# A change to a kernel

A Trainium2 kernel in Tile. Each change is traced through the code before it is run; then its result is given, and at the end why.

## The inputs

The reference program's inputs, by name, type and shape:

~~~text
x: float32 [8, 2048, 64]
adj: float32 [2048, 2048]
L0_gnn_H: float32 [2048, 64]
L0_gnn_W: float32 [64, 64]
L0_gnn_W_ind: float32 [64, 64]
L0_gnn_a_node: float32 [64]
L0_gnn_a_gn: float32 [64]
L0_gnn_a_ge: float32 [64]
L0_gnn_fcW: float32 [64, 128]
L0_gnn_fcb: float32 [128]
L0_gnn_av: float32 [128]
L1_gnn_W: float32 [64, 64]
L2_gnn_node_embeddings: float32 [2048, 16]
L2_gnn_weights_pool: float32 [16, 4, 64, 64]
L2_gnn_bias_pool: float32 [16, 64]
L3_gnn_intervention_value: float32 [1, 64]
L3_gnn_W1: float32 [64, 128]
L3_gnn_b1: float32 [64]
L3_gnn_W2: float32 [64, 64]
L3_gnn_b2: float32 [64]
~~~

## The kernel

This version passes the check below. Parts that the changes do not touch are left out, as marked.

~~~python
from contextlib import ExitStack
import concourse.bass as bass
import concourse.tile as tile
from concourse import mybir
from concourse.masks import make_identity, make_upper_triangular
from concourse._compat import with_exitstack
F32 = mybir.dt.float32
F32R = mybir.dt.float32r
BF16 = mybir.dt.bfloat16
I32 = mybir.dt.int32
U32 = mybir.dt.uint32
U8 = mybir.dt.uint8
# ... lines 13 to 15 left out
PSUM = bass.MemoryType.PSUM
DRAM = bass.MemoryType.DRAM
# ... lines 18 to 20 left out
BINS = 16
# ... lines 22 to 54 left out
):
    nc = tc.nc
    B, N, F = x.shape
    E = h_ne.shape[1]
    D = emb.shape[1]
    P = 128
    NT = N // P
    NP = B // 2
    C = 512
    NCH = N // C
    JT = C // P
    BF = B * F
    assert 2 * F == P and 2 * E == P and fc_w.shape[1] == P and B == 8 and N % C == 0 and BF == C
    const = ctx.enter_context(tc.tile_pool(name="const", bufs=1))
    dram = ctx.enter_context(tc.tile_pool(name="dram", bufs=1, space=DRAM))
    adj_pool = ctx.enter_context(tc.tile_pool(name="adj", bufs=1, side="right"))
    def cols(c, n=C):
        return slice(c * n, (c + 1) * n)
    turn = [0]
    def evacuate(dst, src):
        turn[0] ^= 1
        if turn[0]:
            nc.scalar.copy(dst, src)
        else:
            nc.vector.tensor_copy(dst, src)
    def on_diagonal(pool, w, name):
        t = pool.tile([P, P], F32, name=name)
        nc.vector.memset(t, 0.0)
        for b in range(2):
            nc.sync.dma_start(t[b * F:(b + 1) * F, b * F:(b + 1) * F], w)
        return t
    def column(pool, v, name, times):
        n = v.shape[0]
        t = pool.tile([P, 1], F32, name=name)
        for i in range(times):
            nc.sync.dma_start(t[i * n:(i + 1) * n, :], v.rearrange("(n o) -> n o", o=1))
        return t
    def to_rows(psum, tag, bufs, tiles):
        t = psum.tile([P, C], F32, tag=tag, name=tag, bufs=bufs)
        for j, a in enumerate(tiles):
            nc.tensor.transpose(t[:, cols(j, P)], a, ident)
        return t
    def layernorm(pool, r, dst, groups=2 * JT):
        mean = pool.tile([P, groups], F32, tag="ln_m", name="ln_m", bufs=2)
        nc.vector.tensor_reduce(mean, r, AX.X, ALU.add)
        xc = pool.tile([P, groups, F], F32, tag="ln_c", name="ln_c", bufs=1)
        nc.vector.scalar_tensor_tensor(
            xc, mean[:, :, None].to_broadcast([P, groups, F]), -1.0 / F, r,
            op0=ALU.mult, op1=ALU.add,
        )
        nc.scalar.activation(r, xc, AF.Square)
        var = pool.tile([P, groups], F32, tag="ln_v", name="ln_v", bufs=2)
        nc.vector.tensor_reduce(var, r, AX.X, ALU.add)
        vare = pool.tile([P, groups], F32, tag="ln_e", name="ln_e", bufs=2)
        nc.vector.tensor_scalar(vare, var, 1.0 / F, EPS, op0=ALU.mult, op1=ALU.add)
        rstd = pool.tile([P, groups], F32, tag="ln_r", name="ln_r", bufs=2)
        nc.gpsimd.tensor_tensor(rstd, vare, neg_half[:, :groups], ALU.pow)
        nc.vector.tensor_tensor(dst, xc, rstd[:, :, None].to_broadcast([P, groups, F]), ALU.mult)
    def grouped(a):
        return a.rearrange("p t (b f) -> p (t b) f", f=F)
    def split(pool, src, tag, bufs, shape):
        hi = pool.tile(shape, F32R, tag=f"{tag}h", name=f"{tag}h", bufs=bufs)
        lo = pool.tile(shape, F32R, tag=f"{tag}l", name=f"{tag}l", bufs=bufs)
        nc.scalar.copy(hi, src)
        nc.vector.tensor_tensor(lo, src, hi, ALU.subtract)
        return hi, lo
    def mm(*args, **kw):
        tc.keep_in_program_order(nc.tensor.matmul(*args, **kw))
    def transpose(dst, src):
        tc.keep_in_program_order(nc.tensor.transpose(dst, src, ident))
    ident = const.tile([P, P], F32, name="ident")
    make_identity(nc, ident)
    ident_r = const.tile([P, P], F32R, name="ident_r")
    nc.vector.tensor_copy(ident_r, ident)
# ... lines 129 to 134 left out
    dinv = const.tile([P, NT], F32, name="dinv")
    rank4 = const.tile([P, NP, NT], U32, name="rank4")
    wrong = const.tile([P, 6], F32, name="wrong")
    nc.vector.memset(wrong, 0.0)
    hy_scope = ExitStack()
    hy = hy_scope.enter_context(tc.tile_pool(name="hy", bufs=1))
    tab2 = hy.tile([P, C], F32R, name="tab2")
    ts2 = hy.tile([P, 16], F32R, name="ts2")
    order = hy.tile([P, NT], U32, name="order")
    tri2 = hy.tile([P, P], BF16, name="tri2")
    nc.vector.memset(tri2, 0.0)
# ... lines 146 to 151 stand in the diff
    adj = [adj_pool.tile([P, N], F32R, name=f"adj{t}") for t in range(NT)]
    with tc.tile_pool(name="pa", bufs=1) as pa, tc.tile_pool(name="pa_ps", bufs=1, space=PSUM) as pps:
        m_n = pa.tile([P, NT, E], F32, name="m_n")
        nc.sync.dma_start(m_n, h_ne.rearrange("(t p) e -> p t e", p=P))
        bd66 = pa.tile([P, 2, F + 2], F32, name="bd66")
# ... lines 157 to 163 left out
        for i, v in enumerate((a_node, a_gn)):
            nc.sync.dma_start(a2[:, i:i + 1], v.rearrange("(n o) -> n o", o=1))
        fcb_col = column(pa, fc_b, "fcb_col", 1)
        av_col = column(pa, av, "av_col", 1)
        fcz = pa.tile([P, 2, P], F32, name="fcz")
        nc.vector.memset(fcz, 0.0)
        for b in range(2):
            nc.sync.dma_start(fcz[b * F:(b + 1) * F, b, :], fc_w)
        age = pa.tile([E, F], F32, name="age")
        nc.sync.dma_start(age, bass.AP(tensor=a_ge.tensor, offset=a_ge.offset, ap=[[0, E], [1, F]]))
        xt = {}
        for t in range(NT):
            xt[t] = pa.tile([P, NP, P], F32, tag="xt", name=f"xt{t}", bufs=4)
# ... lines 177 to 180 left out
        for b in range(2):
            s = slice(b * F, (b + 1) * F)
# ... lines 183 to 199 left out
        gt = pa.tile(bins, F32, name="gt")
        nc.vector.tensor_tensor(gt, deg[:, :, None].to_broadcast(bins), i16, ALU.is_gt)
        gts = pa.tile([P, BINS], F32, name="gts")
        nc.vector.tensor_reduce(gts, gt.rearrange("p t b -> p b t"), AX.X, ALU.add)
        gtb = pa.tile([P, BINS], BF16, name="gtb")
        nc.vector.tensor_copy(gtb, gts)
# ... lines 206 to 220 left out
        nc.vector.tensor_tensor(gt, oh, pr, ALU.mult)
        rank = pa.tile([P, NT], F32, name="rank")
        nc.vector.tensor_reduce(rank, gt, AX.X, ALU.add)
        for p in range(NP):
            nc.vector.tensor_scalar(rank4[:, p, :], rank, float(NP), float(p), op0=ALU.mult, op1=ALU.add)
# ... lines 226 to 235 left out
        wide = [P, NT, NT]
# ... lines 237 to 251 left out
        po = pps.tile([P, 2, NT], F32, tag="sm", name="po", bufs=2)
# ... lines 253 to 339 left out
        for b in range(2):
            pf = pps.tile([P, NP, E], F32, tag="sm", name="pf", bufs=2)
# ... lines 342 to 365 left out
    def load_x(dst, p, c):
        for b in range(2):
            eng = nc.sync if b == 0 else nc.scalar
            eng.dma_start(
                dst[:, :, b * F:(b + 1) * F],
                x[2 * p + b, c * C:(c + 1) * C, :].rearrange("(t p) f -> p t f", p=P),
            )
    def product(pool, psum, chunk, plus_identity=False):
        u = [psum.tile([P, C], F32, tag=f"u{c}", name=f"u{c}", bufs=1) for c in range(NCH)]
        for k in range(NCH):
            both = split(pool, chunk(k), "v", 2, [P, JT, P])
            for j in range(JT):
                t = k * JT + j
                for i, half in enumerate(both):
                    for c in range(NCH):
                        own = plus_identity and k == c
                        ends = t == NT - 1 and i == 1
                        nc.tensor.matmul(
                            u[c], lhsT=half[:, j, :], rhs=adj[t][:, cols(c)],
                            start=t == 0 and i == 0, stop=ends and not own,
                        )
                        if own:
                            nc.tensor.matmul(
                                u[c][:, cols(j, P)], lhsT=half[:, j, :], rhs=ident_r,
                                start=False, stop=ends,
                            )
        return u
    with ExitStack() as pb_scope:
        pb = pb_scope.enter_context(tc.tile_pool(name="pb", bufs=1))
        pps = pb_scope.enter_context(tc.tile_pool(name="pb_ps", bufs=1, space=PSUM))
        inv_row = pb.tile([P, N], F32, name="inv_row")
        def products():
# ... lines 398 to 402 left out
            part = {}
# ... lines 404 to 416 left out
            for p in range(NP):
                for g in range(2):
                    own = (2 * g, 2 * g + 1)
                    u = {c: pps.tile([P, C], F32, tag=f"u{c}", name=f"u{c}", bufs=1) for c in own}
                    for t in range(NT):
# ... lines 422 to 434 left out
                            pdc = pps.tile([P, NT], F32, tag="mm", name="pdc", bufs=3)
# ... lines 436 to 444 left out
                        if p == 0 and g == 0 and t in (8, 9, 10, 11):
                            c = t - 8
                            pt = pps.tile([P, C], F32, tag="mm", name="pinv", bufs=3)
# ... lines 448 to 450 left out
                            nc.scalar.copy(inv_row[:, cols(c)], pt)
                    for c in own:
                        ut = pb.tile([P, C], F32, tag="ut", name="ut", bufs=2)
                        nc.vector.tensor_tensor(ut, u[c], inv_row[:, cols(c)], ALU.mult)
                        nc.sync.dma_start(u0_hbm[p][:, cols(c)], ut)
        filler = products()
        def fill(n):
            for _ in range(n):
                next(filler, None)
        slot = pb.tile([P, N], BF16, name="slot")
        with tc.tile_pool(name="pc", bufs=1) as pc:
            hs = pc.tile([P, NT, E], F32, name="hs")
            for t in range(NT):
                nc.gpsimd.indirect_dma_start(
                    out=hs[:, t, :], out_offset=None, in_=h_ne,
                    in_offset=bass.IndirectOffsetOnAxis(ap=order[:, t:t + 1], axis=0),
                )
            for c in range(NCH):
# ... lines 469 to 471 left out
                pt = pps.tile([P, C], F32, tag="mm", name="pt", bufs=3)
# ... lines 473 to 475 left out
                nc.scalar.copy(mt, pt)
                pcm = pps.tile([P, C], F32, tag="mm", name="pcm", bufs=3)
                mm(pcm, lhsT=tri2, rhs=mt, start=True, stop=True)
                nc.vector.tensor_tensor(slot[:, cols(c)], pcm, mt, ALU.mult)
        pl = pb_scope.enter_context(tc.tile_pool(name="pl", bufs=1))
        def begin(t):
            hrow = pl.tile([P, BF + 8], F32, tag="hrow", name="hrow", bufs=2)
            nc.gpsimd.indirect_dma_start(
                out=hrow, out_offset=None, in_=hs_hbm[:],
                in_offset=bass.IndirectOffsetOnAxis(ap=order[:, t:t + 1], axis=0),
            )
            S = sum(n > t for n in SLOT_TILES)
            both = split(pb, hrow[:, 0:BF], "hr", 2, [P, BF])
            ohs = []
            ps = pps.tile([P, 12, 2, B], F32, tag="ps", name="ps", bufs=1)
            for s in range(S):
                o = pl.tile([P, P], F32R, tag="o", name="o", bufs=17)
                nc.gpsimd.tensor_scalar(o, slot[:, cols(t, P)], float(s + 1), None, op0=ALU.is_equal)
                ohs.append(o)
                mm(ps[:, s].rearrange("p i b -> p (i b)"), lhsT=o, rhs=ts2, start=True, stop=True)
# ... lines 496 to 510 left out
        for t in range(NT):
            S, both, ohs, R, co = now
            acc = pl.tile([P, B, F], F32, tag="acc", name="acc", bufs=2)
            for s in range(S):
                pz = pps.tile([P, C], F32, tag="mm", name="pz", bufs=3)
                for i, (l, r) in enumerate(((ident_r, both[0]), (ident_r, both[1]), (ohs[s], tab2))):
                    mm(pz, lhsT=l, rhs=r, start=i == 0, stop=i == 2)
                if s == 0 and t + 1 < NT:
                    fill(3)
                    now = begin(t + 1)
                fill(10)
# ... lines 522 to 524 left out
                nc.scalar.activation(y, z, AF.Exp, bias=-1.0)
# ... lines 526 to 528 left out
                    nc.vector.tensor_tensor(acc, y, cb, ALU.mult)
                else:
                    nc.vector.tensor_tensor(y, y, cb, ALU.mult)
                    nc.gpsimd.tensor_tensor(acc, acc, y, ALU.add)
            nc.sync.dma_start(gs_hbm[t * P:(t + 1) * P, :], acc.rearrange("p b f -> p (b f)"))
# ... lines 534 to 615 stand in the diff
        bias = cp.tile([P, NT, F], F32, name="bias")
        with tc.tile_pool(name="apt", bufs=1) as ap_:
            el = ap_.tile([P, N], F32R, name="el")
            er = ap_.tile([P, N], F32R, name="er")
            with tc.tile_pool(name="apt0", bufs=1) as a0:
# ... lines 621 to 626 left out
                nc.scalar.copy(el, et)
                nc.scalar.copy(er, et)
                for part, e, rows in ((0, el, (32, 64)), (1, el, (96, 128)), (2, er, (64, 128))):
                    s = slice(*rows)
                    nc.vector.tensor_tensor(e[s, :], et[s, :], e[s, :], ALU.subtract)
# ... lines 632 to 637 left out
                with tc.tile_pool(name="bias_ps", bufs=1, space=PSUM) as xps:
                    nb = C // F
                    for k in range(NT // nb):
                        pb = xps.tile([P, nb, F], F32, tag="bias", name="pb", bufs=2)
# ... lines 642 to 645 left out
                        nc.scalar.copy(bias[:, k * nb:(k + 1) * nb, :], pb)
            with tc.tile_pool(name="apt1", bufs=1) as a1, tc.tile_pool(
                name="apt_ps", bufs=1, space=PSUM
            ) as aps:
                for c in range(NCH):
                    u = [aps.tile([P, C], F32, tag=f"u{p}", name=f"u{p}") for p in range(NP)]
                    acc = a1.tile([P, C], F32, tag="acc", name="acc", bufs=2)
                    for t in range(NT):
                        s = aps.tile([P, C], F32, tag="s", name="s", bufs=3)
                        nc.tensor.matmul(s, lhsT=el[:, cols(t, P)], rhs=er[:, cols(c)], start=True, stop=True)
                        pt = a1.tile([P, C], F32, tag="pt", name="pt", bufs=4)
                        nc.scalar.activation(pt, s, AF.Exp)
                        nc.vector.tensor_scalar(pt, pt, 1.0, None, op0=ALU.max)
                        if t == 0:
                            nc.gpsimd.tensor_copy(acc, pt)
                        else:
# ... lines 662 to 668 stand in the diff
                    rinv = a1.tile([P, C], F32, tag="rinv", name="rinv", bufs=1)
                    nc.vector.reciprocal(rinv, psum_row)
                    for p in range(NP):
                        u3 = a1.tile([P, C], F32, tag="u3", name="u3", bufs=2)
                        nc.vector.tensor_tensor(u3, u[p], rinv, ALU.mult)
                        nc.sync.dma_start(u3_hbm[p][:, cols(c)], u3)
        with tc.tile_pool(name="l2", bufs=1) as lp, tc.tile_pool(name="l2_ps", bufs=1, space=PSUM) as lps:
            OD = F * D
            wp = lp.tile([P, 2, OD], F32, name="wp")
            for k in range(2):
                nc.sync.dma_start(wp[:, k, :], w_pool[k * P:(k + 1) * P, :])
            nc.vector.tensor_tensor(wp[0:F, 0, :], wp[0:F, 0, :], wp[0:F, 1, :], ALU.subtract)
            nc.vector.tensor_scalar(wp[0:F, 1, :], wp[0:F, 1, :], 2.0, None, op0=ALU.mult)
# ... lines 682 to 688 stand in the diff
                    pt = to_rows(lps, "tr", 1, [ut[:, cols(j, P)] for j in range(JT)])
                    evacuate(u1n[:, c * JT:(c + 1) * JT, :], pt.rearrange("p (t f) -> p t f", f=P))
# ... lines 691 to 700 stand in the diff
                    for b in range(2):
                        evacuate(xg[b][F:P, 0, :], pt[halves[b], :])
                    for b in range(2):
                        evacuate(xg[b][0:F, 1, :], u[c][halves[b], :])
                        nc.sync.dma_start(xg[b][F:P, 1, :], u3_hbm[p][halves[b], cols(c)])
                    r = lp.tile([P, JT, 2, F], F32, tag="r", name="r", bufs=1)
                    for b in range(2):
                        for j in range(JT):
                            e_b = emb_n[:, c * JT + j:c * JT + j + 1, :].to_broadcast([P, OH, D])
                            for k in range(OD // C):
                                py = lps.tile([P, OH, D], F32, tag="y", name="py", bufs=3)
# ... lines 712 to 719 left out
                    for b in range(2):
                        nc.gpsimd.tensor_tensor(
                            r[:, :, b, :], r[:, :, b, :], bias[:, c * JT:(c + 1) * JT, :], ALU.add
                        )
                    r3 = r.rearrange("p t b f -> p t (b f)")
                    nc.gpsimd.tensor_tensor(r3, r3, xs, ALU.add)
                    layernorm(lp, grouped(r3), grouped(xs))
    STEPS = 3
    with tc.tile_pool(name="l3", bufs=1) as lp, tc.tile_pool(name="l3_ps", bufs=1, space=PSUM) as lps:
        bd_v = on_diagonal(lp, w31_t[0:F, :], "bd_v")
        bd_e = on_diagonal(lp, w31_t[F:2 * F, :], "bd_e")
        bd_o = on_diagonal(lp, w32_t, "bd_o")
        bd_2 = on_diagonal(lp, w32, "bd_2")
        b1 = column(lp, b31, "b1", 2)
        b2c = column(lp, b32, "b2c", 2)
        ivc = column(lp, iv[0], "ivc", 2)
# ... lines 736 to 744 left out
        for dst, l, r in ((bd_v2, bd_2, bd_v), (bd_e2, bd_2, bd_e), (be[:, 0, :], b2c.to_broadcast([P, P]), bd_e)):
            pm = lps.tile([P, P], F32, tag="mm", name="pm", bufs=2)
            nc.tensor.matmul(pm, lhsT=l, rhs=r, start=True, stop=True)
            nc.vector.tensor_copy(dst, pm)
# ... lines 749 to 762 stand in the diff
            for j in range(JT):
                mm(pr[:, j, :], lhsT=h[:, cols(j, P)], rhs=w, start=True, stop=True)
            src = pr
            if bias is not None:
                src = lp.tile([P, JT, P], F32, tag="src", name="src", bufs=1)
                nc.vector.tensor_tensor(src, pr, bias.to_broadcast([P, JT, P]), ALU.add)
            hi[c] = lp.tile([P, JT, P], F32R, tag=f"hi{c}", name=f"hi{c}", bufs=1)
            lo[c] = lp.tile([P, JT, P], F32R, tag=f"lo{c}", name=f"lo{c}", bufs=1)
            nc.scalar.copy(hi[c], src)
            nc.vector.tensor_tensor(lo[c], src, hi[c], ALU.subtract)
# ... lines 773 to 779 stand in the diff
                nc.vector.tensor_copy(h[:, 0:1], ivc)
            return h
        def finish(p, c, h):
            po = lps.tile([P, JT, P], F32, tag="mm", name="po", bufs=2)
            for j in range(JT):
# ... lines 785 to 791 stand in the diff
                    out[2 * p + b, c * C:(c + 1) * C, :].rearrange("(t p) f -> p t f", p=P),
                    r[:, :, b * F:(b + 1) * F],
                )
        left = lp.tile([P, NT, NCH], F32, name="left")
        checks = [(t, k) for t in range(NT) for k in range(NCH)]
        def check():
            t, k = checks.pop(0)
            a = lp.tile([P, C], F32, tag="a", name="a", bufs=1)
            nc.sync.dma_start(a, adj_t[t * P:(t + 1) * P, cols(k)])
            nc.vector.scalar_tensor_tensor(
                a, a, 1.0, adj[t][:, cols(k)].bitcast(F32), op0=ALU.mult, op1=ALU.not_equal,
                accum_out=left[:, t, k:k + 1],
            )
            if not checks:
# ... lines 806 to 808 left out
                def add_up():
                    pl = lps.tile([1, 1], F32, tag="mm", name="pl", bufs=2)
                    mm(pl, lhsT=total, rhs=ones[:, 0:1], start=True, stop=True)
                    nc.vector.tensor_copy(bad, pl)
                later(40, add_up)
        h = [first_h(0, c) for c in range(NCH)]
        for c in range(NCH):
            factor(c, h[c], bd_e, None)
        for p in range(NP):
            h_next = [None] * NCH
            for step in range(STEPS):
                last = step == STEPS - 1
                w_v, bias = (bd_v, b1) if step == 0 else (bd_v2, b1s)
                for g in range(2):
                    own = (2 * g, 2 * g + 1)
                    u = {c: lps.tile([P, C], F32, tag=f"u{c}", name=f"u{c}", bufs=1) for c in own}
                    for c in own:
                        mm(u[c], lhsT=w_v, rhs=h[c], start=True, stop=False)
                        tick()
                    if last and p + 1 < NP:
                        for c in own:
                            def prepare(c=c):
                                h_next[c] = first_h(p + 1, c)
                            later(2 if g else 40, prepare)
                    for t in range(NT):
                        if checks and t in (2, 7, 12):
                            check()
                        for half in (hi, lo):
                            for c in own:
                                mm(
                                    u[c], lhsT=half[t // JT][:, t % JT, :], rhs=adj[t][:, cols(c)],
                                    start=False, stop=t == NT - 1 and half is lo,
                                )
                                tick()
                        if g == 1 and last and p + 1 < NP and t % JT == JT - 1 and t < NT - 1:
                            later(3, lambda c=t // JT: factor(c, h_next[c], bd_e, None))
                    for i, c in enumerate(own):
                        h[c] = lp.tile([P, C], F32, tag=f"h{c}", name=f"h{c}", bufs=2)
                        if i == 0:
                            nc.scalar.activation(h[c], u[c], AF.Relu, bias=bias)
                        else:
                            nc.vector.tensor_scalar(h[c], u[c], bias, 0.0, op0=ALU.add, op1=ALU.max)
                        if last:
                            later(8 + 6 * i, lambda c=c, h=h[c], p=p: finish(p, c, h))
                        else:
                            at = 8 + 6 * i if g == 1 else 18 + 16 * i
                            later(at, lambda c=c: factor(c, h[c], bd_e2, be))
                    if g == 1 and last and p + 1 < NP:
                        factor(NCH - 1, h_next[NCH - 1], bd_e, None)
            h = h_next
        while pending:
            tick()
@with_exitstack
def tile_gnn_general(
    ctx: ExitStack,
# ... lines 864 to 869 left out
    w_ind: bass.AP,
# ... lines 871 to 887 left out
):
    nc = tc.nc
    B, N, F = x.shape
    E = h_en.shape[0]
    D = emb.shape[1]
    P = 128
    NT = N // P
    NP = B // 2
    C = 512
    NCH = N // C
    JT = C // P
    assert 2 * F == P and 2 * E == P and fc_w.shape[1] == P and B % 2 == 0 and N % C == 0
    const = ctx.enter_context(tc.tile_pool(name="const", bufs=1))
    dram = ctx.enter_context(tc.tile_pool(name="dram", bufs=1, space=DRAM))
    def cols(c, n=C):
        return slice(c * n, (c + 1) * n)
    xn = const.tile([P, NP, NT, P], F32, name="xn")
# ... lines 905 to 919 left out
    def evacuate(dst, src):
        turn[0] ^= 1
        if turn[0]:
            nc.scalar.copy(dst, src)
        else:
            nc.vector.tensor_copy(dst, src)
    def on_diagonal(pool, w, name):
        t = pool.tile([P, P], F32, name=name)
        nc.vector.memset(t, 0.0)
        for b in range(2):
            nc.sync.dma_start(t[b * F:(b + 1) * F, b * F:(b + 1) * F], w)
        return t
    def column(pool, v, name, times):
        n = v.shape[0]
        t = pool.tile([P, 1], F32, name=name)
        for i in range(times):
            nc.sync.dma_start(t[i * n:(i + 1) * n, :], v.rearrange("(n o) -> n o", o=1))
        return t
# ... lines 938 to 944 left out
    def to_rows(psum, tag, bufs, tiles):
        t = psum.tile([P, C], F32, tag=tag, name=tag, bufs=bufs)
        for j, a in enumerate(tiles):
            nc.tensor.transpose(t[:, cols(j, P)], a, ident)
        return t
    def layernorm(pool, r, dst, groups=2 * JT):
        mean = pool.tile([P, groups], F32, tag="ln_m", name="ln_m", bufs=2)
        nc.vector.tensor_reduce(mean, r, AX.X, ALU.add)
        xc = pool.tile([P, groups, F], F32, tag="ln_c", name="ln_c", bufs=1)
        nc.vector.scalar_tensor_tensor(
            xc, mean[:, :, None].to_broadcast([P, groups, F]), -1.0 / F, r,
            op0=ALU.mult, op1=ALU.add,
        )
        sq = pool.tile([P, groups, F], F32, tag="ln_s", name="ln_s", bufs=1)
        nc.scalar.activation(sq, xc, AF.Square)
        var = pool.tile([P, groups], F32, tag="ln_v", name="ln_v", bufs=2)
        nc.vector.tensor_reduce(var, sq, AX.X, ALU.add)
        vare = pool.tile([P, groups], F32, tag="ln_e", name="ln_e", bufs=2)
        nc.vector.tensor_scalar(vare, var, 1.0 / F, EPS, op0=ALU.mult, op1=ALU.add)
        rstd = pool.tile([P, groups], F32, tag="ln_r", name="ln_r", bufs=2)
        nc.gpsimd.tensor_tensor(rstd, vare, neg_half[:, :groups], ALU.pow)
        nc.vector.tensor_tensor(dst, xc, rstd[:, :, None].to_broadcast([P, groups, F]), ALU.mult)
    def grouped(a):
        return a.rearrange("p t (b f) -> p (t b) f", f=F)
    with ExitStack() as l0:
        c0 = l0.enter_context(tc.tile_pool(name="c0", bufs=1))
        bd_w = on_diagonal(c0, w0, "bd_w")
        bd_ind = on_diagonal(c0, w_ind, "bd_ind")
        fcb_col = column(c0, fc_b, "fcb_col", 1)
        av_col = column(c0, av, "av_col", 1)
        fcz = c0.tile([P, 2, P], F32, name="fcz")
        nc.vector.memset(fcz, 0.0)
        avz = c0.tile([P, 2, 2, P], F32, name="avz")
# ... lines 978 to 983 left out
        with ExitStack() as hy:
            keep = hy.enter_context(tc.tile_pool(name="keep", bufs=1))
            h_t, gn_b, c_t, half_ge, neg_ha, one_a = ([] for _ in range(6))
            with tc.tile_pool(name="pre", bufs=1) as pre, tc.tile_pool(
                name="pre_ps", bufs=2, space=PSUM
            ) as pps:
# ... lines 990 to 1003 left out
                for p in range(NP):
# ... lines 1005 to 1014 left out
                    for c in range(NCH):
                        tiles = range(c * JT, (c + 1) * JT)
                        pt = to_rows(pps, "tr", 2, [xn[:, p, t, :] for t in tiles])
                        evacuate(x_t[:, cols(c)], pt)
                        ph = pps.tile([P, C], F32, tag="mm", name="ph", bufs=4)
                        nc.tensor.matmul(ph, lhsT=bd_w, rhs=x_t[:, cols(c)], start=True, stop=True)
                        evacuate(ht[:, cols(c)], ph)
                        pn = pps.tile([P, C], F32, tag="mm", name="pn", bufs=4)
# ... lines 1023 to 1028 left out
                        pg = pps.tile([P, C], F32, tag="mm", name="pg", bufs=4)
                        nc.tensor.matmul(pg, lhsT=bd_gn, rhs=ht[:, cols(c)], start=True, stop=True)
                        evacuate(gb[:, cols(c)], pg)
                        psc = pps.tile([P, C], F32, tag="mm", name="psc", bufs=4)
# ... lines 1033 to 1044 left out
                    for c in range(NCH):
                        tiles = range(c * JT, (c + 1) * JT)
                        pt = to_rows(pps, "tr", 2, [lg[:, cols(t, P)] for t in tiles])
# ... lines 1048 to 1077 left out
                    pf = pps.tile([P, 2, E], F32, tag="sm", name="pf")
# ... lines 1079 to 1098 left out
                    wide = [P, NT * 2, E]
# ... lines 1100 to 1105 left out
                    for c in range(NCH):
                        tiles = range(c * JT, (c + 1) * JT)
                        pt = to_rows(
                            pps, "tr", 2, [cn[:, t].rearrange("p b e -> p (b e)") for t in tiles]
# ... lines 1110 to 1112 left out
            with tc.tile_pool(name="edge", bufs=1) as ep, tc.tile_pool(
                name="edge_ps", bufs=2, space=PSUM
            ) as eps:
# ... lines 1116 to 1121 left out
                for p in range(NP):
                    for hf in range(N // W):
                        acc = eps.tile([P, W], F32, tag="acc", name=f"acc{p}_{hf}")
                        for e in range(E):
# ... lines 1126 to 1132 left out
                            nc.scalar.activation(
                                z, gn_b[p][:, cols(hf, W)], AF.Tanh,
                                bias=half_ge[p][:, e:e + 1], scale=0.5,
                            )
                            d = ep.tile([P, W], F32, tag="d", name="d", bufs=2)
                            nc.scalar.activation(
                                d, h_t[p][:, cols(hf, W)], AF.Identity,
                                bias=neg_ha[p][:, e:e + 1], scale=0.5,
# ... lines 1141 to 1155 left out
        adj_pool = ctx.enter_context(tc.tile_pool(name="adj", bufs=1, side="right"))
        adj = []
# ... lines 1158 to 1162 left out
        def product(psum, lhs, plus_identity=False):
            u = [psum.tile([P, C], F32, tag=f"u{c}", name=f"u{c}", bufs=1) for c in range(NCH)]
            for t in range(NT):
                for c in range(NCH):
                    own = plus_identity and t // JT == c
                    nc.tensor.matmul(
                        u[c], lhsT=lhs(t), rhs=adj[t][:, cols(c)],
                        start=t == 0, stop=t == NT - 1 and not own,
                    )
                    if own:
                        nc.tensor.matmul(
                            u[c][:, cols(t % JT, P)], lhsT=lhs(t), rhs=ident,
                            start=False, stop=t == NT - 1,
                        )
            return u
        dinv = const.tile([P, NT], F32, name="dinv")
        with tc.tile_pool(name="deg_b", bufs=1) as dbp:
            inv_deg = dbp.tile([P, N], F32, name="inv_deg")
            with tc.tile_pool(name="deg", bufs=1) as dp, tc.tile_pool(
                name="deg_ps", bufs=2, space=PSUM
            ) as dps:
                part = dp.tile([P, N], F32, name="part")
# ... lines 1185 to 1187 left out
                for c in range(NCH):
                    pd = dps.tile([P, C], F32, tag="pd", name="pd")
# ... lines 1190 to 1201 left out
            with tc.tile_pool(name="mix", bufs=1) as mp, tc.tile_pool(
                name="mix_ps", bufs=1, space=PSUM
            ) as mps:
                for p in range(NP):
                    u = product(mps, lambda t, p=p: xn[:, p, t, :])
                    for c in range(NCH):
                        gt = mp.tile([P, C], F32, tag="gt", name="gt", bufs=2)
                        nc.sync.dma_start(gt, g_hbm[p][:, cols(c)])
                        ut = mp.tile([P, C], F32, tag="ut", name="ut", bufs=2)
                        nc.scalar.copy(ut, u[c])
                        pi = mps.tile([P, C], F32, tag="mm", name="pi", bufs=4)
                        nc.tensor.matmul(pi, lhsT=bd_ind, rhs=ut, start=True, stop=True)
                        ind = mp.tile([P, C], F32, tag="ind", name="ind", bufs=2)
# ... lines 1215 to 1218 left out
                                pf = mps.tile([P, C], F32, tag="mm", name="pf", bufs=4)
                                nc.tensor.matmul(pf, lhsT=fcz[:, b, :], rhs=src, start=True, stop=True)
                                t1 = mp.tile([P, C], F32, tag="t1", name="t1", bufs=4)
                                nc.scalar.activation(t1, pf, AF.Tanh, bias=fcb_col)
                                tt.append((b, k, t1))
                        pd = mps.tile([P, C], F32, tag="mm", name="pd", bufs=4)
                        for i, (b, k, t1) in enumerate(tt):
                            nc.tensor.matmul(pd, lhsT=avz[:, b, k, :], rhs=t1, start=i == 0, stop=i == 3)
                        th = mp.tile([P, C], F32, tag="th", name="th", bufs=1)
# ... lines 1228 to 1236 left out
    with tc.tile_pool(name="l1", bufs=1) as lp, tc.tile_pool(name="l1_ps", bufs=1, space=PSUM) as lps:
        bd_w1 = on_diagonal(lp, w1_t, "bd_w1")
# ... lines 1239 to 1245 left out
                ut = lp.tile([P, C], F32, tag="ut", name="ut", bufs=3)
                evacuate(ut, u[c])
                po = lps.tile([P, JT, P], F32, tag="mm", name="po", bufs=4)
# ... lines 1249 to 1258 left out
    with tc.tile_pool(name="l2c", bufs=1) as cp:
        emb_n = cp.tile([P, NT, D], F32, name="emb_n")
        nc.scalar.dma_start(emb_n, emb.rearrange("(t p) d -> p t d", p=P))
        bias = cp.tile([P, NT, F], F32, name="bias")
        with tc.tile_pool(name="apt", bufs=1) as ap_:
# ... lines 1264 to 1268 left out
            with tc.tile_pool(name="max_ps", bufs=1, space=PSUM) as xps:
                rmax = ap_.tile([P, NT], F32, name="rmax")
                for t in range(NT):
                    part = ap_.tile([P, 2], F32, tag="part", name="part", bufs=2)
# ... lines 1273 to 1290 left out
                    pb = xps.tile([P, nb, F], F32, tag="bias", name="pb", bufs=2)
# ... lines 1292 to 1296 left out
            with tc.tile_pool(name="apt_ps", bufs=1, space=PSUM) as aps:
# ... lines 1298 to 1303 left out
                        pt = ap_.tile([P, C], F32, tag="pt", name="pt", bufs=4)
# ... lines 1305 to 1324 left out
        with tc.tile_pool(name="l2", bufs=1) as lp, tc.tile_pool(name="l2_ps", bufs=1, space=PSUM) as lps:
# ... lines 1326 to 1336 left out
                    ut = lp.tile([P, C], F32, tag="ut", name="ut", bufs=1)
# ... lines 1338 to 1346 left out
                    pt = to_rows(lps, "tr", 1, [xn[:, p, t, :] for t in tiles])
                    for b in range(2):
                        evacuate(xg[b][0:F, 0, :], pt[halves[b], :])
                    pt = to_rows(lps, "tr", 1, [u1n[:, t, :] for t in tiles])
# ... lines 1351 to 1377 left out
    with tc.tile_pool(name="l3", bufs=1) as lp, tc.tile_pool(name="l3_ps", bufs=1, space=PSUM) as lps:
# ... lines 1379 to 1403 left out
                        ut = lp.tile([P, C], F32, tag="ut", name="ut", bufs=2)
# ... lines 1405 to 1408 left out
                        ph = lps.tile([P, C], F32, tag="mm", name="ph", bufs=4)
# ... lines 1410 to 1413 left out
                        po = lps.tile([P, JT, P], F32, tag="mm", name="po", bufs=4)
# ... lines 1415 to 1449 left out
def kernel(**inputs):
# ... lines 1451 to 1456 left out
    B, N, F = a["x"].shape
# ... lines 1458 to 1487 left out
    for name, v in arrays.items():
        v = np.ascontiguousarray(v)
        feeds[f"in_{name}"] = v
        args[name] = nc.dram_tensor(
# ... lines 1492 to 1498 left out
~~~

## The check

Each version is built for the chip and then run in the instruction-level simulator with its race detector on. The run must end, and the outputs must be finite and agree with the reference within bounds. A version can fail by a data race, a semaphore race, a deadlock, NaN or inf, wrong values, a read of memory that it has not written, or a refusal by the build. The simulator fills memory that was never written with NaN and refuses most reads of bytes that still belong to an earlier tile. Tile gives a tile its slot at its first write; tiles of one tag take their slots in the order in which the code first writes them, while other ready work may be reordered; a deadlock over slots is found when the kernel is built.

## Change 1, to the kernel above

~~~diff
--- before.py
+++ after.py
@@ -146,6 +146,8 @@
     make_upper_triangular(nc, tri2[0:E, 0:E], 1.0, diag=True)
     nc.vector.tensor_copy(tri2[E:P, E:P], tri2[0:E, 0:E])
     hs_hbm = dram.tile([N, BF + 8], F32, name="hs_hbm")
+    x1_hbm = [dram.tile([P, NT, P], F32, name=f"x1_hbm{p}") for p in range(NP)]
+    x2_hbm = dram.tile([P, NT, P], F32, name="x2_hbm")
     gs_hbm = dram.tile([N, BF], F32, name="gs_hbm")
     u0_hbm = [dram.tile([P, N], F32, name=f"u0_hbm{p}") for p in range(NP)]
     u3_hbm = [dram.tile([P, N], F32, name=f"u3_hbm{p}") for p in range(NP)]
@@ -534,82 +536,175 @@
         for _ in filler:
             pass
     hy_scope.close()
-    const2 = ctx.enter_context(tc.tile_pool(name="const2", bufs=1))
-    xn = const2.tile([P, NP, NT, P], F32, name="xn")
-    with tc.tile_pool(name="mix", bufs=1) as mp, tc.tile_pool(name="mix_ps", bufs=1, space=PSUM) as mps:
-        bd_ind = on_diagonal(mp, w_ind, "bd_ind")
-        fcb_col = column(mp, fc_b, "fcb_col", 1)
-        av_col = column(mp, av, "av_col", 1)
-        fcz = mp.tile([P, 2, P], F32, name="fcz")
-        nc.vector.memset(fcz, 0.0)
-        avz = mp.tile([P, 2, 2, P], F32, name="avz")
-        nc.vector.memset(avz, 0.0)
+    pending = []
+    def later(n, f):
+        pending.append([n, f])
+    def tick():
+        for e in pending:
+            e[0] -= 1
+        while pending and pending[0][0] <= 0:
+            pending.pop(0)[1]()
+    xn = [None] * NP
+    xn01 = ctx.enter_context(tc.tile_pool(name="xn01", bufs=1))
+    for p in range(2):
+        xn[p] = xn01.tile([P, NT, P], F32, name=f"xn{p}")
+    l1_scope = ExitStack()
+    lp = l1_scope.enter_context(tc.tile_pool(name="l1", bufs=1))
+    lps = l1_scope.enter_context(tc.tile_pool(name="l1_ps", bufs=1, space=PSUM))
+    mix_scope = ExitStack()
+    mp = mix_scope.enter_context(tc.tile_pool(name="mix", bufs=1))
+    bd_w1 = on_diagonal(lp, w1_t, "bd_w1")
+    bd_ind = on_diagonal(mp, w_ind, "bd_ind")
+    fcb_col = column(mp, fc_b, "fcb_col", 1)
+    av_col = column(mp, av, "av_col", 1)
+    fcz = mp.tile([P, 2, P], F32, name="fcz")
+    nc.vector.memset(fcz, 0.0)
+    avz = mp.tile([P, 2, P], F32, name="avz")
+    nc.vector.memset(avz, 0.0)
+    for b in range(2):
+        s = slice(b * F, (b + 1) * F)
+        nc.sync.dma_start(fcz[s, b, :], fc_w)
+        nc.vector.tensor_copy(avz[:, b, s], av_col.to_broadcast([P, F]))
+    g_rows = gs_hbm[:].rearrange("n (p f) -> (n p) f", f=P)
+    def wide(c):
+        return slice(c * JT, (c + 1) * JT)
+    gts, inds, tts = {}, {}, {}
+    def mix_parts(i):
+        p, c = divmod(i, NCH)
+        gn = mp.tile([P, JT, P], F32, tag="gn", name="gn", bufs=2)
+        for j in range(JT):
+            nc.gpsimd.indirect_dma_start(
+                out=gn[:, j, :], out_offset=None, in_=g_rows,
+                in_offset=bass.IndirectOffsetOnAxis(ap=rank4[:, p, c * JT + j:c * JT + j + 1], axis=0),
+            )
+        ut = mp.tile([P, C], F32, tag="ut0", name="ut0", bufs=2)
+        nc.sync.dma_start(ut, u0_hbm[p][:, cols(c)])
+        pi = lps.tile([P, C], F32, tag="mm", name="pi", bufs=4)
+        mm(pi, lhsT=bd_ind, rhs=ut, start=True, stop=True)
+        inds[i] = mp.tile([P, C], F32, tag="ind", name="ind", bufs=2)
+        nc.vector.tensor_copy(inds[i], pi)
+        pg = lps.tile([P, C], F32, tag="mm", name="pg", bufs=4)
+        for j in range(JT):
+            transpose(pg[:, cols(j, P)], gn[:, j, :])
+        gts[i] = mp.tile([P, C], F32, tag="gt", name="gt", bufs=2)
+        nc.scalar.activation(gts[i], pg, AF.Identity, bias=-1.0)
+    def mix_scores(i):
+        tts[i] = []
         for b in range(2):
-            s = slice(b * F, (b + 1) * F)
-            nc.sync.dma_start(fcz[s, b, :], fc_w)
-            nc.vector.tensor_copy(avz[:, b, 0, s], av_col.to_broadcast([P, F]))
-            nc.vector.tensor_scalar(avz[:, b, 1, s], avz[:, b, 0, s], -1.0, None, op0=ALU.mult)
-        g_rows = gs_hbm[:].rearrange("n (p f) -> (n p) f", f=P)
+            t1 = []
+            for src in (inds[i], gts[i]):
+                pf = lps.tile([P, C], F32, tag="mm", name="pf", bufs=4)
+                mm(pf, lhsT=fcz[:, b, :], rhs=src, start=True, stop=True)
+                t1.append(mp.tile([P, C], F32, tag="t1", name="t1", bufs=4))
+                nc.scalar.activation(t1[-1], pf, AF.Tanh, bias=fcb_col)
+            nc.gpsimd.tensor_tensor(t1[0], t1[0], t1[1], ALU.subtract)
+            tts[i].append(t1[0])
+    def mix_weigh(i):
+        pd = lps.tile([P, C], F32, tag="mm", name="pd", bufs=4)
+        for b in range(2):
+            mm(pd, lhsT=avz[:, b, :], rhs=tts[i][b], start=b == 0, stop=b == 1)
+        th = mp.tile([P, C], F32, tag="th", name="th", bufs=1)
+        nc.scalar.activation(th, pd, AF.Tanh, scale=0.5)
+        ind, gt = inds[i], gts[i]
+        nc.vector.tensor_tensor(ind, ind, gt, ALU.subtract)
+        nc.vector.scalar_tensor_tensor(ind, th, 1.0, ind, op0=ALU.add, op1=ALU.mult)
+        nc.vector.scalar_tensor_tensor(ind, ind, 0.5, gt, op0=ALU.mult, op1=ALU.add)
+    def mix_end(i):
+        p, c = divmod(i, NCH)
+        r = lp.tile([P, JT, P], F32, tag="r", name="r", bufs=3)
+        load_x(r, p, c)
+        pt = lps.tile([P, C], F32, tag="mm", name="pt", bufs=4)
+        for j in range(JT):
+            transpose(pt[:, cols(j, P)], inds[i][:, cols(j, P)])
+        nc.vector.tensor_tensor(r, pt.rearrange("p (t f) -> p t f", f=P), r, ALU.add)
+        layernorm(lp, grouped(r), grouped(r))
+        nc.sync.dma_start(x1_hbm[p][:, wide(c), :], r)
+    part = [None] * NCH
+    def l1_parts(p, c):
+        y = lp.tile([P, JT, P], F32, tag="y", name="y", bufs=2)
+        nc.sync.dma_start(y, x1_hbm[p][:, wide(c), :])
+        nc.vector.tensor_tensor(y, y, dinv[:, wide(c), None].to_broadcast([P, JT, P]), ALU.mult)
+        part[c] = split(lp, y, f"v{c}", 1, [P, JT, P])
+    def l1_end(p, c, ut):
+        po = lps.tile([P, JT, P], F32, tag="mm", name="po", bufs=4)
+        for j in range(JT):
+            mm(po[:, j, :], lhsT=ut[:, cols(j, P)], rhs=bd_w1, start=True, stop=True)
+        x1 = lp.tile([P, JT, P], F32, tag="y", name="x1", bufs=2)
+        nc.sync.dma_start(x1, x1_hbm[p][:, wide(c), :])
+        r = lp.tile([P, JT, P], F32, tag="r", name="r", bufs=3)
+        nc.vector.tensor_tensor(r, po, dinv[:, wide(c), None].to_broadcast([P, JT, P]), ALU.mult)
+        nc.gpsimd.tensor_tensor(r, r, x1, ALU.add)
+        if p != 2:
+            layernorm(lp, grouped(r), grouped(xn[p][:, wide(c), :]))
+        else:
+            layernorm(lp, grouped(r), grouped(r))
+            nc.sync.dma_start(x2_hbm[:, wide(c), :], r)
+    def layer1(p):
+        for g in range(2):
+            own = (2 * g, 2 * g + 1)
+            u = {c: lps.tile([P, C], F32, tag=f"u{c}", name=f"u{c}", bufs=1) for c in own}
+            for t in range(NT):
+                for i in range(2):
+                    for c in own:
+                        end = t == NT - 1 and i == 1
+                        mm(
+                            u[c], lhsT=part[t // JT][i][:, t % JT, :], rhs=adj[t][:, cols(c)],
+                            start=t == 0 and i == 0, stop=end and t // JT != c,
+                        )
+                        tick()
+                        yield
+                        if t // JT == c:
+                            mm(
+                                u[c][:, cols(t % JT, P)], lhsT=part[c][i][:, t % JT, :], rhs=ident_r,
+                                start=False, stop=end,
+                            )
+                            tick()
+                            yield
+                if g == 1 and p + 1 < NP and t % JT == JT - 1:
+                    l1_parts(p + 1, t // JT)
+            for k, c in enumerate(own):
+                ut = lp.tile([P, C], F32, tag="ut", name="ut", bufs=2)
+                if k == 0:
+                    nc.scalar.copy(ut, u[c])
+                else:
+                    nc.vector.tensor_copy(ut, u[c])
+                later(6 + 8 * k, lambda p=p, c=c, ut=ut: l1_end(p, c, ut))
+    def all_pairs():
         for p in range(NP):
+            yield from layer1(p)
+    filler = all_pairs()
+    def fill(n):
+        for _ in range(n):
+            next(filler, None)
+    steps = NP * NCH
+    for i in range(steps + 1):
+        k = 10 if i > NCH else 0
+        if i < steps:
+            mix_parts(i)
+            fill(k)
+        if i > 0:
+            mix_weigh(i - 1)
+            fill(k)
+        if i < steps:
+            mix_scores(i)
+            fill(k)
+        if i > 0:
+            mix_end(i - 1)
+            fill(k)
+        if i == NCH:
             for c in range(NCH):
-                gn = mp.tile([P, JT, P], F32, tag="gn", name="gn", bufs=2)
-                for j in range(JT):
-                    nc.gpsimd.indirect_dma_start(
-                        out=gn[:, j, :], out_offset=None, in_=g_rows,
-                        in_offset=bass.IndirectOffsetOnAxis(ap=rank4[:, p, c * JT + j:c * JT + j + 1], axis=0),
-                    )
-                ut = mp.tile([P, C], F32, tag="ut", name="ut", bufs=3)
-                nc.sync.dma_start(ut, u0_hbm[p][:, cols(c)])
-                pg = to_rows(mps, "tr", 2, [gn[:, j, :] for j in range(JT)])
-                gt = mp.tile([P, C], F32, tag="gt", name="gt", bufs=2)
-                nc.scalar.activation(gt, pg, AF.Identity, bias=-1.0)
-                pi = mps.tile([P, C], F32, tag="mm", name="pi", bufs=6)
-                nc.tensor.matmul(pi, lhsT=bd_ind, rhs=ut, start=True, stop=True)
-                ind = mp.tile([P, C], F32, tag="ind", name="ind", bufs=2)
-                nc.vector.tensor_copy(ind, pi)
-                tt = []
-                for b in range(2):
-                    for k, src in enumerate((ind, gt)):
-                        pf = mps.tile([P, C], F32, tag="mm", name="pf", bufs=6)
-                        nc.tensor.matmul(pf, lhsT=fcz[:, b, :], rhs=src, start=True, stop=True)
-                        t1 = mp.tile([P, C], F32, tag="t1", name="t1", bufs=4)
-                        nc.scalar.activation(t1, pf, AF.Tanh, bias=fcb_col)
-                        tt.append((b, k, t1))
-                pd = mps.tile([P, C], F32, tag="mm", name="pd", bufs=6)
-                for i, (b, k, t1) in enumerate(tt):
-                    nc.tensor.matmul(pd, lhsT=avz[:, b, k, :], rhs=t1, start=i == 0, stop=i == 3)
-                th = mp.tile([P, C], F32, tag="th", name="th", bufs=1)
-                nc.scalar.activation(th, pd, AF.Tanh, scale=0.5)
-                nc.vector.tensor_tensor(ind, ind, gt, ALU.subtract)
-                nc.vector.scalar_tensor_tensor(ind, th, 1.0, ind, op0=ALU.add, op1=ALU.mult)
-                nc.vector.scalar_tensor_tensor(ind, ind, 0.5, gt, op0=ALU.mult, op1=ALU.add)
-                pt = to_rows(mps, "tr", 2, [ind[:, cols(j, P)] for j in range(JT)])
-                r = mp.tile([P, JT, P], F32, tag="r", name="r", bufs=3)
-                load_x(r, p, c)
-                nc.vector.tensor_tensor(r, pt.rearrange("p (t f) -> p t f", f=P), r, ALU.add)
-                layernorm(mp, grouped(r), grouped(xn[:, p, c * JT:(c + 1) * JT, :]))
-    with tc.tile_pool(name="l1", bufs=1) as lp, tc.tile_pool(name="l1_ps", bufs=1, space=PSUM) as lps:
-        bd_w1 = on_diagonal(lp, w1_t, "bd_w1")
-        for p in range(NP):
-            y = lp.tile([P, NT, P], F32, tag="y", name=f"y{p}", bufs=2)
-            nc.vector.tensor_tensor(
-                y, xn[:, p, :, :], dinv[:, :, None].to_broadcast([P, NT, P]), ALU.mult
-            )
-            u = product(lp, lps, lambda k, y=y: y[:, k * JT:(k + 1) * JT, :], plus_identity=True)
-            for c in range(NCH):
-                ut = lp.tile([P, C], F32, tag="ut", name="ut", bufs=3)
-                evacuate(ut, u[c])
-                po = lps.tile([P, JT, P], F32, tag="mm", name="po", bufs=4)
-                for j in range(JT):
-                    nc.tensor.matmul(po[:, j, :], lhsT=ut[:, cols(j, P)], rhs=bd_w1, start=True, stop=True)
-                r = lp.tile([P, JT, P], F32, tag="r", name="r", bufs=2)
-                ts = slice(c * JT, (c + 1) * JT)
-                xs = xn[:, p, ts, :]
-                nc.vector.tensor_tensor(
-                    r, po, dinv[:, ts, None].to_broadcast([P, JT, P]), ALU.mult
-                )
-                nc.gpsimd.tensor_tensor(r, r, xs, ALU.add)
-                layernorm(lp, grouped(r), grouped(xs))
+                l1_parts(0, c)
+    mix_scope.close()
+    xn23 = ctx.enter_context(tc.tile_pool(name="xn23", bufs=1, side="right"))
+    for p in range(2, NP):
+        xn[p] = xn23.tile([P, NT, P], F32, name=f"xn{p}")
+    fill(40)
+    nc.scalar.dma_start(xn[2], x2_hbm[:])
+    for _ in filler:
+        pass
+    while pending:
+        tick()
+    l1_scope.close()
     with tc.tile_pool(name="l2c", bufs=1) as cp:
         emb_n = cp.tile([P, NT, D], F32, name="emb_n")
         nc.scalar.dma_start(emb_n, emb.rearrange("(t p) d -> p t d", p=P))
@@ -662,7 +757,7 @@
                             nc.gpsimd.tensor_tensor(acc, acc, pt, ALU.add)
                         for p in range(NP):
                             nc.tensor.matmul(
-                                u[p], lhsT=xn[:, p, t, :], rhs=pt, start=t == 0, stop=t == NT - 1
+                                u[p], lhsT=xn[p][:, t, :], rhs=pt, start=t == 0, stop=t == NT - 1
                             )
                     psum_row = aps.tile([P, C], F32, tag="row", name="psum_row")
                     nc.tensor.matmul(psum_row, lhsT=ones, rhs=acc, start=True, stop=True)
@@ -682,7 +777,7 @@
             OH = C // D
             for p in range(NP):
                 u1n = lp.tile([P, NT, P], F32, tag="u1n", name=f"u1n{p}")
-                u = product(lp, lps, lambda k, p=p: xn[:, p, k * JT:(k + 1) * JT, :])
+                u = product(lp, lps, lambda k, p=p: xn[p][:, k * JT:(k + 1) * JT, :])
                 for c in range(NCH):
                     ut = lp.tile([P, C], F32, tag="ut", name="ut", bufs=1)
                     evacuate(ut, u[c])
@@ -691,10 +786,10 @@
                 u = product(lp, lps, lambda k, u1n=u1n: u1n[:, k * JT:(k + 1) * JT, :])
                 for c in range(NCH):
                     tiles = range(c * JT, (c + 1) * JT)
-                    xs = xn[:, p, c * JT:(c + 1) * JT, :]
+                    xs = xn[p][:, c * JT:(c + 1) * JT, :]
                     xg = [lp.tile([P, 2, C], F32, tag="xg", name=f"xg{b}", bufs=2) for b in range(2)]
                     halves = [slice(b * F, (b + 1) * F) for b in range(2)]
-                    pt = to_rows(lps, "tr", 1, [xn[:, p, t, :] for t in tiles])
+                    pt = to_rows(lps, "tr", 1, [xn[p][:, t, :] for t in tiles])
                     for b in range(2):
                         evacuate(xg[b][0:F, 0, :], pt[halves[b], :])
                     pt = to_rows(lps, "tr", 1, [u1n[:, t, :] for t in tiles])
@@ -749,14 +844,6 @@
         pm = lps.tile([P, 1], F32, tag="mm", name="pm1", bufs=2)
         nc.tensor.matmul(pm, lhsT=bd_v, rhs=b2c, start=True, stop=True)
         nc.vector.tensor_tensor(b1s, pm, b1, ALU.add)
-        pending = []
-        def later(n, f):
-            pending.append([n, f])
-        def tick():
-            for e in pending:
-                e[0] -= 1
-            while pending and pending[0][0] <= 0:
-                pending.pop(0)[1]()
         hi, lo = [None] * NCH, [None] * NCH
         def factor(c, h, w, bias):
             pr = lps.tile([P, JT, P], F32, tag="mm", name="pr", bufs=2)
@@ -773,7 +860,7 @@
         def first_h(p, c):
             pt = lps.tile([P, C], F32, tag="tr", name="pt", bufs=2)
             for j in range(JT):
-                transpose(pt[:, cols(j, P)], xn[:, p, c * JT + j, :])
+                transpose(pt[:, cols(j, P)], xn[p][:, c * JT + j, :])
             h = lp.tile([P, C], F32, tag=f"h{c}", name=f"h{c}", bufs=2)
             nc.scalar.copy(h, pt)
             if c == 0:
@@ -785,7 +872,7 @@
                 mm(po[:, j, :], lhsT=h[:, cols(j, P)], rhs=bd_o, start=True, stop=True)
             r = lp.tile([P, JT, P], F32, tag="r", name="r", bufs=1)
             nc.vector.tensor_tensor(r, po, b2.to_broadcast([P, JT, P]), ALU.add)
-            nc.gpsimd.tensor_tensor(r, r, xn[:, p, c * JT:(c + 1) * JT, :], ALU.add)
+            nc.gpsimd.tensor_tensor(r, r, xn[p][:, c * JT:(c + 1) * JT, :], ALU.add)
             layernorm(lp, grouped(r), grouped(r))
             for b in range(2):
                 nc.sync.dma_start(
~~~

### Trace

1. The diff, in order.
- DRAM tiles `x1_hbm[0..3]` and `x2_hbm`, each [128, NT, 128], are added.
- `const2` and its four-pair `xn` go; `xn[0]`, `xn[1]` live in `xn01`, and `xn[2]`, `xn[3]` in a right-side `xn23` opened later.
- The mixing stage is split into `mix_parts`, `mix_scores`, `mix_weigh` and `mix_end`. It shares PSUM tag "mm" (4) with layer 1.
- `avz` loses its sign axis; the two tanh results are subtracted on GpSimd instead.
- Layer 1 becomes a generator run by `fill`, with delayed `l1_end`.
- Later reads change from `xn[:, p, ...]` to `xn[p][:, ...]`; `later`/`tick` move up.

2. Sizes. `own = (2 * g, 2 * g + 1)` with g in 0..1 gives NCH = 4, so N = 2048, NT = 16, JT = 4; B = 8 gives NP = 4. PSUM in `l1_ps`: "mm" takes 4 banks and u0..u3 one each, 8 of 8. `mix` opens no PSUM pool. It fits exactly.

3. SBUF at its peak, in bytes per partition.
- adj: 16 × 8192 = 131072. xn01: 16384.
- l1: bd_w1 512, r 6144, y 4096, v0..v3 h and l 16384, ut 4096, ln_c 2048, small ln 256, in all 33536.
- mix: bd_ind 512, two columns 64 when padded, fcz 1024, avz 1024, gn, ut0, ind, gt 4096 each, t1 8192, th 2048, in all 29248.
- Sum 210240. The Trainium skill's SBUF page gives 224 KiB less a 16 KiB scratch, about 208 KiB, so about 2,600 are left for `const`. Its printed tiles take ident 512, ident_r 512, rank4 256, dinv 64, wrong 32, in all 1376. Remaining: about 1,200, for lines 129 to 134 and any other hidden constant. A [128,128] `ones` of 512 and a short `neg_half` would fit. The hidden lines prevent an exact total; no printed line overflows.

4. `xn23` after `mix_scope.close()`. 29248 bytes are freed and 16384 taken on the other side. Pools close in stack order on the left: mix, then l1. On the right, xn23 sits on adj. Later stages hold 32 KiB of xn as before.

5. How many yields does the filler make? In one g, each t gives 2 × 2 = 4, and own diagonal matmuls add 2 per t for 4 t's per own chunk, 16 in all. That is 64 + 16 = 80 per g, 160 per pair, 640 in total. The driver calls 40 for each i = 5..15, and 20 at i = 16: 460 calls. `fill(40)` makes 500.

6. Is x1 written before `l1_parts` reads it? Pair 0: at i = 4, `mix_end(3)` precedes the four `l1_parts(0, c)`. Pair 1: reads come in g = 1 of pair 0, after yields 96, 112, 136, 160, so in calls 97, 113, 137, 161. `mix_end(4..7)` is traced before calls 31, 71, 111, 151. Pair 2 shifts both by 160: reads at 257, 273, 297, 321; writes before 191, 231, 271, 311. Pair 3: reads at 417, 433, 457, 481; writes before 351, 391, 431, and 451 for `mix_end(15)` (i = 16: weigh, 441–450, then end). Every read follows its write, the tightest by two calls at 431 against 433. Tile then orders the DMAs on that DRAM tile.

7. Is `x2_hbm` whole before `nc.scalar.dma_start(xn[2], x2_hbm[:])`? Pair 2 ends at yield 480. Call 481 queues `l1_end(2, 2)` with 6 and `l1_end(2, 3)` with 14, then ticks once for each call: they fire at calls 486 and 494. Chunks 0 and 1 fired early in g = 1. All four are in the code before call 500 returns, six calls to spare.

8. Does `l1_end` for pair 3 meet `xn[3] = None`? Its first firing comes after g = 0 of pair 3, about call 566, when `xn[3]` exists. Pair 2 takes the `else` branch and never touches `xn[2]`. All of `xn[3]` is written before layer 2: `for _ in filler` and `while pending: tick()` drain it.

9. Overwriting `part`: tags v{c}h and v{c}l have one slot. `l1_parts(p + 1, t // JT)` runs after t % 4 == 3 in g = 1. Both g have then used that chunk, its diagonal matmuls included. The Python list entry changes only afterwards.

10. Accumulation flags. `start=t == 0 and i == 0` covers the whole bank u[c]; diagonal matmuls add with start False. For c = 3 the last is the ident_r matmul, with `stop=end`; for c = 0..2 the adjacency matmul at t = 15 stops. Other interleaved matmuls start groups only in "mm" banks. The PSUM page says a start clears bits only in its own bank, so u is untouched.

11. Could slots form a cycle with PE held in program order? `ind` and `gt` (2): iteration i writes entry i while entry i−1 lives; entry i−2 ended at i−1. `t1` (4): `mix_weigh(i - 1)` precedes `mix_scores(i)`, so four are free. PSUM "mm": each tile is evacuated inside its function. `ut` (2): its `l1_end` comes 6 or 14 ticks later, well before the next pair of writes 80 ticks on. `y` and `r` begin and end inside one function. All waits point backwards in code order.

12. Arithmetic and operands. Old pd was av·tanh(ind) − av·tanh(gt) per half; new pd is av·(difference), start at b = 0, stop at b = 1. GpSimd reads only SBUF `t1`, `r` and `x1`. In `layernorm(lp, grouped(r), grouped(r))`, xc is taken before r is squared, and dst is written after var is read.

13. Late-bound names: `lp`, `lps`, `wide`, `gts`, `filler` are rebound, but the old generator is exhausted earlier and pending work is drained before the next `with ... as lp`.

14. Nothing found fails. The riskiest access is the load of `xn[2]` from `x2_hbm`, closed by `fill(40)` reaching call 500 past 494. The tight SBUF sum with hidden constants is the residual doubt. The forecast is a pass.

Verdict before the run: it passes the check (chance of passing: 84 in 100).

### Result

The version passed the check. It also gave the right result on a Trainium2 chip.

## Why change 1 passed

A near version produced NaN or inf:

~~~text
NonfiniteError: x2_hbm_102 has 131072 nan elements, 50%
~~~

From that version to this one:

~~~diff
--- before.py
+++ after.py
@@ -699,4 +699,5 @@
     for p in range(2, NP):
         xn[p] = xn23.tile([P, NT, P], F32, name=f"xn{p}")
+    fill(40)
     nc.scalar.dma_start(xn[2], x2_hbm[:])
     for _ in filler:
~~~

The weakest place is `nc.scalar.dma_start(xn[2], x2_hbm[:])`. It loads all of `x2_hbm`, but chunks 2 and 3 of pair 2 are stored only when delayed `l1_end` calls fire. The printed driver loop makes 460 generator calls (11 × 40 + 20). Pair 2 ends at yield 480. Call 481 queues the two ends with 6 and 14 ticks and ticks once itself, so they are traced in calls 486 and 494. `fill(40)` raises the count to 500, so both stores precede the load.

The near version lacks only that line. There the load is traced after call 460, when only chunks 0 and 1 (calls 406 and 414) have been stored. `x2_hbm` has 128 × 16 × 128 = 262144 elements; two of four chunks are 131072, the 50% in the message. The message names the buffer; that the load is the failing access follows from the one-line difference.

The deciding rule is Tile's: a dependency is tracked in the order the code issues accesses, so a load traced before its producer cannot wait for it. The check's NaN fill made the early read visible. The passing version also gave the right result on a chip; no chip run of the near version is shown.

The trace in hindsight. The forecast was right, and step 7 decided it: 494 against 500, resting on the 460 and 500 counted in step 5; both recount correctly.

Step 6 is false in "the tightest by two calls at 431 against 433". 431 belongs to chunk 2 of pair 3, read at 457; 433 reads chunk 1, written before 391. The tightest pairs are 151 against 161 and 311 against 321, ten calls. Its conclusion stands.

Step 12 is false in "GpSimd reads only SBUF `t1`, `r` and `x1`": `layernorm` also has GpSimd read `vare` and `neg_half`.

Step 3 rested on the left-out constants; the pass settles that they fit.

To carry over. When a generator with delayed callbacks is interleaved with a driver loop, count the calls up to each whole-buffer load and check that every callback that stores into that buffer has been traced by then.
